# A change to a kernel

A Trainium2 kernel in Tile for eight cores. Each change is traced through the code before it is run; then its result is given, and at the end why.

## The inputs

From the reference program:

~~~python
kernel_name = 'mk_flamingo_gated_d1_seqx_r2_74310a'
~~~

The reference program's inputs, by name, type and shape, before any split over the cores:

~~~text
x: bfloat16 [16, 512, 512]
ctx_1024: bfloat16 [16, 512, 512]
g_xattn: bfloat16 [1]
g_ffn: bfloat16 [1]
L0_ffn_w1: bfloat16 [2048, 512]
L0_ffn_b1: bfloat16 [2048]
L0_ffn_w2: bfloat16 [512, 2048]
L0_ffn_b2: bfloat16 [512]
~~~

## The kernel

This version passes the check below.

~~~python
import concourse.bass as bass
import concourse.tile as tile
from concourse import mybir
from concourse.libnrt import PhysicalAddress, get_dma_mask_from_physical, logical_to_physical_core_id
from concourse.masks import make_identity
F32 = mybir.dt.float32
BF = mybir.dt.bfloat16
F16 = mybir.dt.float16
U16 = mybir.dt.uint16
ALU = mybir.AluOpType
ACTF = mybir.ActivationFunctionType
GROUP8 = [list(range(8))]
SC = 2.0**116
FLOOR = 2.0**-6
EDGE = 16.0 * 1.0325
NT = 8
def input_shard_spec():
    ax = ("core_a", "core_b", "hbm")
    return {
        "x": (ax, None, None),
        "ctx_1024": (ax, None, None),
        "L0_ffn_w1": (ax, None),
        "L0_ffn_w2": (None, ax),
    }
def kernel(tc: tile.TileContext, ins: dict, outs: list) -> None:
    nc = tc.nc
    x_d, c_d = ins["x"], ins["ctx_1024"]
    w1_d, b1_d, w2_d, b2_d = ins["L0_ffn_w1"], ins["L0_ffn_b1"], ins["L0_ffn_w2"], ins["L0_ffn_b2"]
    out_d = outs[0]
    pid = nc.sync.partition_id()
    from contextlib import ExitStack
    with ExitStack() as st:
        cp = st.enter_context(tc.sbuf_pool(name="const", bufs=1))
        wk = st.enter_context(tc.sbuf_pool(name="work", bufs=2))
        ps = st.enter_context(tc.psum_pool(name="ps", bufs=1))
        xb = cp.tile([128, NT, 512], BF, name="xb")
        cb = cp.tile([128, NT, 512], BF, name="cb")
        w1n = cp.tile([128, 2, 512], BF, name="w1n")
        w2n = cp.tile([128, 4, 256], BF, name="w2n")
        xv = x_d.rearrange("b (i p) d -> p (b i) d", p=128)
        cv = c_d.rearrange("b (i p) d -> p (b i) d", p=128)
        gn = cp.tile([128, 2], BF, name="gn")
        b1n = cp.tile([16, 128], BF, name="b1n")
        b2n = cp.tile([128, 512], BF, name="b2n")
        nc.sync.dma_start(out=xb[:, 0:1], in_=xv[:, 0:1])
        nc.sync.dma_start(out=cb[:, 0:2], in_=cv[:, 0:2])
        nc.sync.dma_start(out=xb[:, 1:2], in_=xv[:, 1:2])
        nc.sync.dma_start(out=w1n[:], in_=w1_d.rearrange("(h p) d -> p h d", p=128))
        nc.sync.dma_start(out=w2n[:], in_=w2_d.rearrange("(c p) h -> p c h", p=128))
        nc.sync.dma_start(out=b1n[:], in_=b1_d.rearrange("(c p) -> c p", p=128))
        nc.sync.dma_start(out=gn[:, 0:1], in_=ins["g_xattn"][:].partition_broadcast(128))
        nc.sync.dma_start(out=gn[:, 1:2], in_=ins["g_ffn"][:].partition_broadcast(128))
        nc.sync.dma_start(out=cb[:, 2:3], in_=cv[:, 2:3])
        nc.sync.dma_start(out=xb[:, 2:4], in_=xv[:, 2:4])
        nc.sync.dma_start(out=cb[:, 3:5], in_=cv[:, 3:5])
        nc.sync.dma_start(out=b2n[:], in_=b2_d[:].partition_broadcast(128))
        nc.sync.dma_start(out=xb[:, 4:8], in_=xv[:, 4:8])
        nc.sync.dma_start(out=cb[:, 5:8], in_=cv[:, 5:8])
        ident = cp.tile([128, 128], BF, name="ident")
        make_identity(nc, ident[:])
        tri = cp.tile([128, 2, 128], BF, name="tri")
        nc.gpsimd.memset(tri[:], 1.0)
        nc.gpsimd.affine_select(out=tri[:, 0], in_=tri[:, 0], compare_op=ALU.is_ge, fill=0.0, base=0,
                                pattern=[[-1, 128]], channel_multiplier=1)
        nc.gpsimd.affine_select(out=tri[:, 1], in_=tri[:, 1], compare_op=ALU.is_ge, fill=0.0, base=0,
                                pattern=[[1, 128]], channel_multiplier=-1)
        mhalf = cp.tile([128, 1], F32, name="mhalf")
        nc.gpsimd.memset(mhalf[:], -0.5)
        tg = cp.tile([128, 2], F32, name="tg")
        nc.scalar.activation(tg[:], gn[:], ACTF.Tanh)
        bq = cp.tile([128, 512], F16, name="bq")
        vv = cp.tile([128, NT, 16, 33], BF, name="vv")
        nc.gpsimd.memset(vv[:, :, :, 32:33], 1.0)
        w1m = cp.tile([128, 4, 256], BF, name="w1m")
        w2m = cp.tile([128, 2, 512], BF, name="w2m")
        w1a = cp.tile([128, 8, 4, 256], BF, name="w1a")
        w2a = cp.tile([128, 8, 2, 512], BF, name="w2a")
        b1s = cp.tile([128, 16], F32, name="b1s")
        w2t = cp.tile([128, 2, 512], BF, name="w2t")
        w2s = cp.tile([128, 1024], BF, name="w2s")
        w2g = cp.tile([128, 1024], BF, name="w2g")
        qT = cp.tile([128, 4, NT * 128], BF, name="qT")
        kT = cp.tile([128, 4, NT * 128], BF, name="kT")
        rv = [cp.tile([128, 7, 512], BF, name=f"rv{t}") for t in range(NT)]
        ov = out_d.rearrange("(r b) (i p) d -> b i p r d", b=2, p=128)
        scale = 1.0 / 32.0**0.5
        V, G, A, P = nc.vector, nc.gpsimd, nc.scalar, nc.tensor
        def tpose(dst, src, tag="tp", bufs=1, eng="v"):
            t = ps.tile([128, 4, 128], BF, name=tag, bufs=bufs)
            for k, s in enumerate(src):
                P.transpose(t[:, k], s, ident[:])
            if eng == "v":
                V.tensor_copy(dst, t[:])
            else:
                A.activation(dst, t[:], ACTF.Copy)
        def norm(src, tag):
            s6 = wk.tile([128, 6], F32, name="s6" + tag)
            mv = wk.tile([128, 2], F32, name="mv" + tag)
            rs = wk.tile([128, 1], F32, name="rs" + tag)
            xh = wk.tile([128, 512], BF, name="xh" + tag)
            V.bn_stats(s6[:], src)
            V.bn_aggr(mv[:], s6[:])
            G.tensor_scalar(rs[:], mv[:, 1:2], 1e-5, None, op0=ALU.add)
            G.tensor_tensor(rs[:], rs[:], mhalf[:], op=ALU.pow)
            V.tensor_scalar(xh[:], src, mv[:, 0:1], rs[:], op0=ALU.subtract, op1=ALU.mult)
            return xh
        def kprep(t, tag="tp", bufs=1, eng="v"):
            tpose(kT[:, :, t * 128:(t + 1) * 128], [cb[:, t, k * 128:(k + 1) * 128] for k in range(4)], tag, bufs, eng)
            V.tensor_copy(vv[:, t, :, 0:32], cb[:, t].rearrange("p (h e) -> p h e", h=16))
        def qprep(t, tag="tp", bufs=1, eng="v"):
            xh = norm(xb[:, t], "q")
            tpose(qT[:, :, t * 128:(t + 1) * 128], [xh[:, k * 128:(k + 1) * 128] for k in range(4)], tag, bufs, eng)
        def keys(t):
            lo, hi = (t // 4) * 4, (t // 4) * 4 + 3
            return [j for j in (t - 1, t, t + 1) if lo <= j <= hi]
        pt, at, x1, xT, hq, f2, ob, fl = {}, {}, {}, {}, {}, {}, {}, {}
        def S(t, kc):
            js = keys(t)
            n = len(js)
            s = ps.tile([128, 4, 512], F32, name="s", bufs=1)
            for jj, j in enumerate(js):
                for hh in range(4):
                    P.matmul(s[:, hh, jj * 128:(jj + 1) * 128],
                             lhsT=kT[32 * hh:32 * hh + 32, kc, j * 128:(j + 1) * 128],
                             rhs=qT[32 * hh:32 * hh + 32, kc, t * 128:(t + 1) * 128],
                             start=True, stop=True, tile_position=(32 * hh, 0))
            p = wk.tile([128, 4, 3, 128], BF, name="p", bufs=4)
            pt[t, kc] = p
            A.activation(p[:, :, 0:n], s[:].rearrange("p h (j q) -> p h j q", j=4)[:, :, 0:n], ACTF.Exp, scale=scale)
            if js[0] < t:
                G.affine_select(out=p[:, :, 0], in_=p[:, :, 0], compare_op=ALU.is_ge, fill=0.0, base=0,
                                pattern=[[0, 4], [-1, 128]], channel_multiplier=1)
            if js[-1] > t:
                G.affine_select(out=p[:, :, n - 1], in_=p[:, :, n - 1], compare_op=ALU.is_ge, fill=0.0, base=0,
                                pattern=[[0, 4], [1, 128]], channel_multiplier=-1)
        def AV(t, kc):
            js = keys(t)
            n = len(js)
            if kc == 0:
                at[t] = wk.tile([128, 512], F32, name="att")
            p = pt.pop((t, kc))
            av = ps.tile([128, 4, 33], F32, name="tp", bufs=1)
            for hh in range(4):
                for jj, j in enumerate(js):
                    P.matmul(av[:, hh], lhsT=p[:, hh, jj], rhs=vv[:, j, kc * 4 + hh], start=jj == 0, stop=jj == n - 1)
            rc = wk.tile([128, 4], F32, name="rc")
            V.reciprocal(rc[:], av[:, :, 32])
            V.scalar_tensor_tensor(at[t][:, kc * 128:(kc + 1) * 128].rearrange("p (h e) -> p h e", h=4), av[:, :, 0:32],
                                   tg[:, 0:1], rc[:].unsqueeze(2).broadcast_to([128, 4, 32]), op0=ALU.mult, op1=ALU.mult)
        def res1(t):
            x1[t] = wk.tile([128, 512], F32, name="x1", bufs=4)
            G.tensor_tensor(x1[t][:], at.pop(t)[:], xb[:, t], op=ALU.add)
            fl[t] = norm(x1[t][:], "f")
        def TP(t):
            xT[t] = wk.tile([128, 4, 128], BF, name="xT")
            xh = fl.pop(t)
            tpose(xT[t][:], [xh[:, c * 128:(c + 1) * 128] for c in range(4)])
        def F1(t, pc):
            if pc == 0:
                hq[t] = wk.tile([128, 16, 128], BF, name="hq")
            hb = wk.tile([128, 4, 128], BF, name="hb", bufs=3)
            f = ps.tile([128, 4, 128], F32, name="f1", bufs=2)
            for c in range(4):
                hc = pc * 4 + c
                for k in range(4):
                    P.matmul(f[:, c], lhsT=w1a[:, hc // 2, k, (hc % 2) * 128:(hc % 2) * 128 + 128], rhs=xT[t][:, k],
                             start=k == 0, stop=k == 3)
            for c in range(4):
                A.activation(hb[:, c], f[:, c], ACTF.Relu, bias=b1s[:, pc * 4 + c:pc * 4 + c + 1], scale=SC)
            fl[t, pc] = hb
        def Q(t, pc):
            hb = fl.pop((t, pc))
            hg = wk.tile([128, 512], BF, name="hg")
            b, g = hb[:].rearrange("p a b -> p (a b)"), hg[:]
            q = hq[t][:, pc * 4:pc * 4 + 4].rearrange("p a b -> p (a b)")
            V.tensor_scalar(g, b, SC * FLOOR, EDGE, op0=ALU.max, op1=ALU.mult)
            V.tensor_scalar(g.bitcast(U16), g.bitcast(U16), 0x7F80, 0x0040, op0=ALU.bitwise_and, op1=ALU.bitwise_or)
            V.tensor_tensor(q, b, g, op=ALU.add)
            V.tensor_tensor(q, q, g, op=ALU.subtract)
        def F2(t, pc):
            if pc == 0:
                f2[t] = ps.tile([128, 512], F32, name="f2", bufs=1)
            for hc in range(pc * 4, pc * 4 + 4):
                P.matmul(f2[t][:], lhsT=hq[t][:, hc], rhs=w2a[:, hc // 2, hc % 2], start=hc == 0, stop=hc == 15)
        def fin(t):
            o16 = wk.tile([128, 512], F16, name="o16")
            V.tensor_tensor(o16[:], f2.pop(t)[:], bq[:], op=ALU.add)
            ob[t] = wk.tile([128, 512], BF, name="ob", bufs=4)
            V.scalar_tensor_tensor(ob[t][:], o16[:], tg[:, 1:2], x1[t][:], op0=ALU.mult, op1=ALU.add)
        def send(cc, t):
            for arm in tc.SwitchCoreId([mybir.EngineType.Pool], n=256):
                rank = arm.logical % 8
                base = arm.logical - rank
                phys = [logical_to_physical_core_id(base + r, arm.node_id_4) % 128 for r in range(8)]
                me = int(arm) % 128
                if rank:
                    dst = PhysicalAddress.from_phys(phys[0], node_id=arm.node_id_4)
                    cc.remote_dma(rv[t][:, rank - 1], ob[t][:], remote_sem=cc.sems[t], pid=dst.pnc,
                                  routing_id=dst.rid, dma_engine_mask=get_dma_mask_from_physical(me, phys[0]))
                else:
                    if t == 0:
                        cc.wait_entry_barrier(synchronizes=[])
                    n = sum(bin(get_dma_mask_from_physical(p, me)).count("1") for p in phys[1:])
                    cc.wait_inc(cc.sems[t], n, acquire=[rv[t][:]])
            b, i = t // 4, t % 4
            nc.sync.dma_start(out=ov[b, i, :, 0], in_=ob[t][:])
            nc.sync.dma_start(out=ov[b, i, :, 1:8], in_=rv[t][:], cond=pid < 1, cond_hint=False)
        ET = mybir.EngineType
        order = {ET.PE, ET.Activation, ET.DVE, ET.Pool}
        with tc.manual_schedule(engines=order):
            kprep(0, "f1", 2, "a")
            kprep(1, "f1", 2, "a")
            qprep(0)
            S(0, 0)
            for h in range(2):
                tpose(w1m[:, :, h * 128:(h + 1) * 128], [w1n[:, h, k * 128:(k + 1) * 128] for k in range(4)], "f1", 2)
        with tc.collective(replica_groups=GROUP8, shared_outs=[w1a[:], w2a[:]], sems=2) as cc:
            with tc.manual_schedule(engines=order):
                n1 = cc.remote_dma_broadcast_einops(w1a[:].rearrange("p r k f -> p r (k f)"),
                                                    w1m[:].rearrange("p k f -> p (k f)"),
                                                    remote_sem=cc.sems[0], repeat="R p f -> S p R f")
                cc.wait_inc(cc.sems[0], n1, acquire=[w1a[:]])
                S(0, 1)
                for h in range(2):
                    tpose(w2t[:, h].rearrange("p (k c) -> p k c", k=4),
                          [w2n[:, k, h * 128:(h + 1) * 128] for k in range(4)], "f2", 1)
                w2f = w2t[:].rearrange("p a b -> p (a b)")
                V.tensor_scalar(w2s[:], w2f, SC, None, op0=ALU.mult)
                V.tensor_scalar(w2g[:].bitcast(U16), w2f.bitcast(U16), 0x7FFF, None, op0=ALU.bitwise_and)
                V.tensor_scalar(w2g[:], w2g[:], FLOOR, SC * EDGE, op0=ALU.max, op1=ALU.mult)
                V.tensor_scalar(w2g[:].bitcast(U16), w2g[:].bitcast(U16), 0x7F80, 0x0040,
                                op0=ALU.bitwise_and, op1=ALU.bitwise_or)
                V.tensor_tensor(w2s[:], w2s[:], w2g[:], op=ALU.add)
                V.tensor_tensor(w2s[:], w2s[:], w2g[:], op=ALU.subtract)
                V.tensor_scalar(w2m[:].rearrange("p a b -> p (a b)"), w2s[:], 1.0 / SC, 1.0 / SC,
                                op0=ALU.mult, op1=ALU.mult)
                n2 = cc.remote_dma_broadcast_einops(w2a[:].rearrange("p r k f -> p r (k f)"),
                                                    w2m[:].rearrange("p k f -> p (k f)"),
                                                    remote_sem=cc.sems[1], repeat="R p f -> S p R f")
                cc.wait_inc(cc.sems[1], n2, acquire=[w2a[:]])
        with tc.collective(replica_groups=GROUP8, shared_outs=[r[:] for r in rv], sems=NT) as cc:
            with tc.manual_schedule(engines=order):
                A.activation(tg[:], gn[:], ACTF.Tanh)
                b1p = ps.tile([128, 16], BF, name="tp", bufs=1)
                P.transpose(b1p[:], b1n[:], ident[0:16, 0:16])
                V.tensor_scalar(b1s[:], b1p[:], SC, None, op0=ALU.mult)
                AV(0, 0)
                S(0, 2)
                qprep(1, "f2", 1, "a")
                AV(0, 1)
                S(0, 3)
                kprep(2, "f2", 1, "a")
                AV(0, 2)
                S(1, 0)
                AV(0, 3)
                res1(0)
                S(1, 1)
                AV(1, 0)
                kprep(3, "f1", 2)
                TP(0)
                S(1, 2)
                AV(1, 1)
                V.tensor_copy(bq[:], b2n[:])
                S(1, 3)
                qprep(2, "f2", 1)
                for t in range(NT):
                    a, c, d = t + 1, t + 2, t + 3
                    F1(t, 0)
                    if a < NT:
                        AV(a, 2)
                    F1(t, 1)
                    Q(t, 0)
                    if a < NT:
                        AV(a, 3)
                        res1(a)
                    F1(t, 2)
                    Q(t, 1)
                    F1(t, 3)
                    Q(t, 2)
                    if c < NT:
                        S(c, 0)
                    F2(t, 0)
                    Q(t, 3)
                    if a < NT:
                        TP(a)
                    if c < NT:
                        S(c, 1)
                    F2(t, 1)
                    if d < NT:
                        qprep(d)
                    if c < NT:
                        S(c, 2)
                        AV(c, 0)
                    F2(t, 2)
                    if d + 1 < NT:
                        kprep(d + 1)
                    if c < NT:
                        S(c, 3)
                        AV(c, 1)
                    F2(t, 3)
                    fin(t)
                    send(cc, t)
~~~

## The check

Each version is built for the chip and then run in the instruction-level simulator with its race detector on. The run must end, and the outputs must be finite and agree with the reference within bounds. A version can fail by a data race, a semaphore race, a deadlock, NaN or inf, wrong values, a read of memory that it has not written, or a refusal by the build. The simulator fills memory that was never written with NaN and refuses most reads of bytes that still belong to an earlier tile. Tile gives a tile its slot at its first write; tiles of one tag take their slots in the order in which the code first writes them, while other ready work may be reordered; a deadlock over slots is found when the kernel is built. The race detector takes semaphore waits and drains, with what follows from them, as order. Queue order serves between TensorE's matmuls and transposes, except in the row-tile case below; on another engine it does not order a compute instruction's write after an earlier compute instruction's read, whatever the distance. It also counts as data races, when nothing orders them, two engines on one PSUM bank and 32-partition quadrant, reads included; two matmuls from different row tiles of one tiling mode into one bank and quadrant; and two Pool instructions in which different Q7 cores both read or both write the same 16 partitions, the cores being counted from each operand's start partition. A wait on an engine's compute instruction covers its earlier compute instructions. Most reads of SBUF or PSUM bytes last written under another tensor's name are refused, padding included.

## Change 1, to the kernel above

~~~diff
--- before.py
+++ after.py
@@ -17,8 +17,6 @@
 def input_shard_spec():
     ax = ("core_a", "core_b", "hbm")
     return {
-        "x": (ax, None, None),
-        "ctx_1024": (ax, None, None),
         "L0_ffn_w1": (ax, None),
         "L0_ffn_w2": (None, ax),
     }
@@ -37,37 +35,32 @@
         cb = cp.tile([128, NT, 512], BF, name="cb")
         w1n = cp.tile([128, 2, 512], BF, name="w1n")
         w2n = cp.tile([128, 4, 256], BF, name="w2n")
-        xv = x_d.rearrange("b (i p) d -> p (b i) d", p=128)
-        cv = c_d.rearrange("b (i p) d -> p (b i) d", p=128)
+        xv = x_d[bass.ds(pid * 2, 2)].rearrange("b (i p) d -> p (b i) d", p=128)
+        cv = c_d[bass.ds(pid * 2, 2)].rearrange("b (i p) d -> p (b i) d", p=128)
         gn = cp.tile([128, 2], BF, name="gn")
         b1n = cp.tile([16, 128], BF, name="b1n")
         b2n = cp.tile([128, 512], BF, name="b2n")
+        nc.sync.dma_start(out=w1n[:], in_=w1_d.rearrange("(h p) d -> p h d", p=128))
         nc.sync.dma_start(out=xb[:, 0:1], in_=xv[:, 0:1])
         nc.sync.dma_start(out=cb[:, 0:2], in_=cv[:, 0:2])
         nc.sync.dma_start(out=xb[:, 1:2], in_=xv[:, 1:2])
-        nc.sync.dma_start(out=w1n[:], in_=w1_d.rearrange("(h p) d -> p h d", p=128))
-        nc.sync.dma_start(out=w2n[:], in_=w2_d.rearrange("(c p) h -> p c h", p=128))
-        nc.sync.dma_start(out=b1n[:], in_=b1_d.rearrange("(c p) -> c p", p=128))
         nc.sync.dma_start(out=gn[:, 0:1], in_=ins["g_xattn"][:].partition_broadcast(128))
         nc.sync.dma_start(out=gn[:, 1:2], in_=ins["g_ffn"][:].partition_broadcast(128))
+        nc.sync.dma_start(out=w2n[:], in_=w2_d.rearrange("(c p) h -> p c h", p=128))
         nc.sync.dma_start(out=cb[:, 2:3], in_=cv[:, 2:3])
         nc.sync.dma_start(out=xb[:, 2:4], in_=xv[:, 2:4])
+        nc.sync.dma_start(out=b1n[:], in_=b1_d.rearrange("(c p) -> c p", p=128))
         nc.sync.dma_start(out=cb[:, 3:5], in_=cv[:, 3:5])
         nc.sync.dma_start(out=b2n[:], in_=b2_d[:].partition_broadcast(128))
         nc.sync.dma_start(out=xb[:, 4:8], in_=xv[:, 4:8])
         nc.sync.dma_start(out=cb[:, 5:8], in_=cv[:, 5:8])
+        mhalf = cp.tile([128, 1], F32, name="mhalf")
+        nc.gpsimd.memset(mhalf[:], -0.5)
         ident = cp.tile([128, 128], BF, name="ident")
         make_identity(nc, ident[:])
-        tri = cp.tile([128, 2, 128], BF, name="tri")
-        nc.gpsimd.memset(tri[:], 1.0)
-        nc.gpsimd.affine_select(out=tri[:, 0], in_=tri[:, 0], compare_op=ALU.is_ge, fill=0.0, base=0,
-                                pattern=[[-1, 128]], channel_multiplier=1)
-        nc.gpsimd.affine_select(out=tri[:, 1], in_=tri[:, 1], compare_op=ALU.is_ge, fill=0.0, base=0,
-                                pattern=[[1, 128]], channel_multiplier=-1)
-        mhalf = cp.tile([128, 1], F32, name="mhalf")
-        nc.gpsimd.memset(mhalf[:], -0.5)
         tg = cp.tile([128, 2], F32, name="tg")
-        nc.scalar.activation(tg[:], gn[:], ACTF.Tanh)
+        warm = cp.tile([128, 1], F32, name="warm")
+        nc.scalar.activation(warm[:], mhalf[:], ACTF.Tanh)
         bq = cp.tile([128, 512], F16, name="bq")
         vv = cp.tile([128, NT, 16, 33], BF, name="vv")
         nc.gpsimd.memset(vv[:, :, :, 32:33], 1.0)
@@ -85,35 +78,34 @@
         ov = out_d.rearrange("(r b) (i p) d -> b i p r d", b=2, p=128)
         scale = 1.0 / 32.0**0.5
         V, G, A, P = nc.vector, nc.gpsimd, nc.scalar, nc.tensor
-        def tpose(dst, src, tag="tp", bufs=1, eng="v"):
+        rcs = cp.tile([128, NT, 16], F32, name="rcs")
+        def keys(t):
+            lo, hi = (t // 4) * 4, (t // 4) * 4 + 3
+            return [j for j in (t - 1, t, t + 1) if lo <= j <= hi]
+        live = {}
+        def tp(src, tag="tp", bufs=1):
             t = ps.tile([128, 4, 128], BF, name=tag, bufs=bufs)
             for k, s in enumerate(src):
                 P.transpose(t[:, k], s, ident[:])
-            if eng == "v":
-                V.tensor_copy(dst, t[:])
-            else:
-                A.activation(dst, t[:], ACTF.Copy)
-        def norm(src, tag):
+            return t
+        def cols(a):
+            return [a[:, k * 128:(k + 1) * 128] for k in range(4)]
+        def ln_stats(tag, t, src):
             s6 = wk.tile([128, 6], F32, name="s6" + tag)
             mv = wk.tile([128, 2], F32, name="mv" + tag)
-            rs = wk.tile([128, 1], F32, name="rs" + tag)
-            xh = wk.tile([128, 512], BF, name="xh" + tag)
             V.bn_stats(s6[:], src)
             V.bn_aggr(mv[:], s6[:])
-            G.tensor_scalar(rs[:], mv[:, 1:2], 1e-5, None, op0=ALU.add)
+            live["mv" + tag, t] = mv
+        def ln_rstd(tag, t):
+            rs = wk.tile([128, 1], F32, name="rs" + tag)
+            G.tensor_scalar(rs[:], live["mv" + tag, t][:, 1:2], 1e-5, None, op0=ALU.add)
             G.tensor_tensor(rs[:], rs[:], mhalf[:], op=ALU.pow)
+            live["rs" + tag, t] = rs
+        def ln_apply(tag, t, src):
+            xh = wk.tile([128, 512], BF, name="xh" + tag)
+            mv, rs = live.pop(("mv" + tag, t)), live.pop(("rs" + tag, t))
             V.tensor_scalar(xh[:], src, mv[:, 0:1], rs[:], op0=ALU.subtract, op1=ALU.mult)
-            return xh
-        def kprep(t, tag="tp", bufs=1, eng="v"):
-            tpose(kT[:, :, t * 128:(t + 1) * 128], [cb[:, t, k * 128:(k + 1) * 128] for k in range(4)], tag, bufs, eng)
-            V.tensor_copy(vv[:, t, :, 0:32], cb[:, t].rearrange("p (h e) -> p h e", h=16))
-        def qprep(t, tag="tp", bufs=1, eng="v"):
-            xh = norm(xb[:, t], "q")
-            tpose(qT[:, :, t * 128:(t + 1) * 128], [xh[:, k * 128:(k + 1) * 128] for k in range(4)], tag, bufs, eng)
-        def keys(t):
-            lo, hi = (t // 4) * 4, (t // 4) * 4 + 3
-            return [j for j in (t - 1, t, t + 1) if lo <= j <= hi]
-        pt, at, x1, xT, hq, f2, ob, fl = {}, {}, {}, {}, {}, {}, {}, {}
+            live["xh" + tag, t] = xh
         def S(t, kc):
             js = keys(t)
             n = len(js)
@@ -125,8 +117,12 @@
                              rhs=qT[32 * hh:32 * hh + 32, kc, t * 128:(t + 1) * 128],
                              start=True, stop=True, tile_position=(32 * hh, 0))
             p = wk.tile([128, 4, 3, 128], BF, name="p", bufs=4)
-            pt[t, kc] = p
+            live["p", t, kc] = p
             A.activation(p[:, :, 0:n], s[:].rearrange("p h (j q) -> p h j q", j=4)[:, :, 0:n], ACTF.Exp, scale=scale)
+        def mask(t, kc):
+            js = keys(t)
+            n = len(js)
+            p = live["p", t, kc]
             if js[0] < t:
                 G.affine_select(out=p[:, :, 0], in_=p[:, :, 0], compare_op=ALU.is_ge, fill=0.0, base=0,
                                 pattern=[[0, 4], [-1, 128]], channel_multiplier=1)
@@ -136,58 +132,72 @@
         def AV(t, kc):
             js = keys(t)
             n = len(js)
-            if kc == 0:
-                at[t] = wk.tile([128, 512], F32, name="att")
-            p = pt.pop((t, kc))
+            p = live.pop(("p", t, kc))
             av = ps.tile([128, 4, 33], F32, name="tp", bufs=1)
             for hh in range(4):
                 for jj, j in enumerate(js):
                     P.matmul(av[:, hh], lhsT=p[:, hh, jj], rhs=vv[:, j, kc * 4 + hh], start=jj == 0, stop=jj == n - 1)
-            rc = wk.tile([128, 4], F32, name="rc")
-            V.reciprocal(rc[:], av[:, :, 32])
-            V.scalar_tensor_tensor(at[t][:, kc * 128:(kc + 1) * 128].rearrange("p (h e) -> p h e", h=4), av[:, :, 0:32],
-                                   tg[:, 0:1], rc[:].unsqueeze(2).broadcast_to([128, 4, 32]), op0=ALU.mult, op1=ALU.mult)
+            live["av", t, kc] = av
+        def rcp(t, kc):
+            V.reciprocal(rcs[:, t, kc * 4:kc * 4 + 4], live["av", t, kc][:, :, 32])
+        def evac(t, kc):
+            if kc == 0:
+                live["at", t] = wk.tile([128, 512], F32, name="att")
+            V.scalar_tensor_tensor(live["at", t][:, kc * 128:(kc + 1) * 128].rearrange("p (h e) -> p h e", h=4),
+                                   live.pop(("av", t, kc))[:, :, 0:32], tg[:, 0:1],
+                                   rcs[:, t, kc * 4:kc * 4 + 4].unsqueeze(2).broadcast_to([128, 4, 32]),
+                                   op0=ALU.mult, op1=ALU.mult)
         def res1(t):
-            x1[t] = wk.tile([128, 512], F32, name="x1", bufs=4)
-            G.tensor_tensor(x1[t][:], at.pop(t)[:], xb[:, t], op=ALU.add)
-            fl[t] = norm(x1[t][:], "f")
-        def TP(t):
-            xT[t] = wk.tile([128, 4, 128], BF, name="xT")
-            xh = fl.pop(t)
-            tpose(xT[t][:], [xh[:, c * 128:(c + 1) * 128] for c in range(4)])
+            x1 = wk.tile([128, 512], F32, name="x1", bufs=4)
+            G.tensor_tensor(x1[:], live.pop(("at", t))[:], xb[:, t], op=ALU.add)
+            live["x1", t] = x1
         def F1(t, pc):
-            if pc == 0:
-                hq[t] = wk.tile([128, 16, 128], BF, name="hq")
             hb = wk.tile([128, 4, 128], BF, name="hb", bufs=3)
             f = ps.tile([128, 4, 128], F32, name="f1", bufs=2)
+            xT = live["xT", t]
             for c in range(4):
                 hc = pc * 4 + c
                 for k in range(4):
-                    P.matmul(f[:, c], lhsT=w1a[:, hc // 2, k, (hc % 2) * 128:(hc % 2) * 128 + 128], rhs=xT[t][:, k],
+                    P.matmul(f[:, c], lhsT=w1a[:, hc // 2, k, (hc % 2) * 128:(hc % 2) * 128 + 128], rhs=xT[:, k],
                              start=k == 0, stop=k == 3)
             for c in range(4):
                 A.activation(hb[:, c], f[:, c], ACTF.Relu, bias=b1s[:, pc * 4 + c:pc * 4 + c + 1], scale=SC)
-            fl[t, pc] = hb
-        def Q(t, pc):
-            hb = fl.pop((t, pc))
-            hg = wk.tile([128, 512], BF, name="hg")
-            b, g = hb[:].rearrange("p a b -> p (a b)"), hg[:]
-            q = hq[t][:, pc * 4:pc * 4 + 4].rearrange("p a b -> p (a b)")
-            V.tensor_scalar(g, b, SC * FLOOR, EDGE, op0=ALU.max, op1=ALU.mult)
-            V.tensor_scalar(g.bitcast(U16), g.bitcast(U16), 0x7F80, 0x0040, op0=ALU.bitwise_and, op1=ALU.bitwise_or)
-            V.tensor_tensor(q, b, g, op=ALU.add)
-            V.tensor_tensor(q, q, g, op=ALU.subtract)
+            live["hb", t, pc] = hb
+        def Q(t, pc, n):
+            if pc == 0 and n == 0:
+                live["hq", t] = wk.tile([128, 16, 128], BF, name="hq")
+            b = live["hb", t, pc][:].rearrange("p a b -> p (a b)")
+            q = live["hq", t][:, pc * 4:pc * 4 + 4].rearrange("p a b -> p (a b)")
+            if n == 0:
+                live["hg", t, pc] = wk.tile([128, 512], BF, name="hg")
+            g = live["hg", t, pc][:]
+            if n == 0:
+                V.tensor_scalar(g, b, SC * FLOOR, EDGE, op0=ALU.max, op1=ALU.mult)
+            elif n == 1:
+                V.tensor_scalar(g.bitcast(U16), g.bitcast(U16), 0x7F80, 0x0040, op0=ALU.bitwise_and, op1=ALU.bitwise_or)
+            elif n == 2:
+                V.tensor_tensor(q, b, g, op=ALU.add)
+            else:
+                V.tensor_tensor(q, q, g, op=ALU.subtract)
+                del live["hb", t, pc], live["hg", t, pc]
         def F2(t, pc):
             if pc == 0:
-                f2[t] = ps.tile([128, 512], F32, name="f2", bufs=1)
+                live["f2", t] = ps.tile([128, 512], F32, name="f2", bufs=1)
             for hc in range(pc * 4, pc * 4 + 4):
-                P.matmul(f2[t][:], lhsT=hq[t][:, hc], rhs=w2a[:, hc // 2, hc % 2], start=hc == 0, stop=hc == 15)
-        def fin(t):
-            o16 = wk.tile([128, 512], F16, name="o16")
-            V.tensor_tensor(o16[:], f2.pop(t)[:], bq[:], op=ALU.add)
-            ob[t] = wk.tile([128, 512], BF, name="ob", bufs=4)
-            V.scalar_tensor_tensor(ob[t][:], o16[:], tg[:, 1:2], x1[t][:], op0=ALU.mult, op1=ALU.add)
+                P.matmul(live["f2", t][:], lhsT=live["hq", t][:, hc], rhs=w2a[:, hc // 2, hc % 2],
+                         start=hc == 0, stop=hc == 15)
+        def o16(t):
+            o = wk.tile([128, 512], F16, name="o16")
+            V.tensor_tensor(o[:], live.pop(("f2", t))[:], bq[:], op=ALU.add)
+            live["o", t] = o
+        def fin(t, eng):
+            ob = wk.tile([128, 512], BF, name="ob", bufs=4)
+            eng.scalar_tensor_tensor(ob[:], live.pop(("o", t))[:], tg[:, 1:2], live.pop(("x1", t))[:],
+                                     op0=ALU.mult, op1=ALU.add)
+            live["ob", t] = ob
         def send(cc, t):
+            ob = live.pop(("ob", t))
+            sem = cc.sems[2 + t]
             for arm in tc.SwitchCoreId([mybir.EngineType.Pool], n=256):
                 rank = arm.logical % 8
                 base = arm.logical - rank
@@ -195,108 +205,170 @@
                 me = int(arm) % 128
                 if rank:
                     dst = PhysicalAddress.from_phys(phys[0], node_id=arm.node_id_4)
-                    cc.remote_dma(rv[t][:, rank - 1], ob[t][:], remote_sem=cc.sems[t], pid=dst.pnc,
+                    cc.remote_dma(rv[t][:, rank - 1], ob[:], remote_sem=sem, pid=dst.pnc,
                                   routing_id=dst.rid, dma_engine_mask=get_dma_mask_from_physical(me, phys[0]))
                 else:
-                    if t == 0:
+                    if t == 0 and ENTRY:
                         cc.wait_entry_barrier(synchronizes=[])
                     n = sum(bin(get_dma_mask_from_physical(p, me)).count("1") for p in phys[1:])
-                    cc.wait_inc(cc.sems[t], n, acquire=[rv[t][:]])
+                    cc.wait_inc(sem, n, acquire=[rv[t][:]])
             b, i = t // 4, t % 4
-            nc.sync.dma_start(out=ov[b, i, :, 0], in_=ob[t][:])
+            nc.sync.dma_start(out=ov[b, i, :, 0], in_=ob[:])
             nc.sync.dma_start(out=ov[b, i, :, 1:8], in_=rv[t][:], cond=pid < 1, cond_hint=False)
+        w2f = w2t[:].rearrange("p a b -> p (a b)")
+        w2q = [
+            lambda: V.tensor_scalar(w2s[:], w2f, SC, None, op0=ALU.mult),
+            lambda: V.tensor_scalar(w2g[:].bitcast(U16), w2f.bitcast(U16), 0x7FFF, None, op0=ALU.bitwise_and),
+            lambda: V.tensor_scalar(w2g[:], w2g[:], FLOOR, SC * EDGE, op0=ALU.max, op1=ALU.mult),
+            lambda: V.tensor_scalar(w2g[:].bitcast(U16), w2g[:].bitcast(U16), 0x7F80, 0x0040,
+                                    op0=ALU.bitwise_and, op1=ALU.bitwise_or),
+            lambda: V.tensor_tensor(w2s[:], w2s[:], w2g[:], op=ALU.add),
+            lambda: V.tensor_tensor(w2s[:], w2s[:], w2g[:], op=ALU.subtract),
+            lambda: V.tensor_scalar(w2m[:].rearrange("p a b -> p (a b)"), w2s[:], 1.0 / SC, 1.0 / SC,
+                                    op0=ALU.mult, op1=ALU.mult),
+        ]
+        def kcopy(t, p, eng):
+            if eng is A:
+                A.activation(kT[:, :, t * 128:(t + 1) * 128], p[:], ACTF.Copy)
+            else:
+                V.tensor_copy(kT[:, :, t * 128:(t + 1) * 128], p[:])
+        def vcopy(t):
+            V.tensor_copy(vv[:, t, :, 0:32], cb[:, t].rearrange("p (h e) -> p h e", h=16))
         ET = mybir.EngineType
-        order = {ET.PE, ET.Activation, ET.DVE, ET.Pool}
-        with tc.manual_schedule(engines=order):
-            kprep(0, "f1", 2, "a")
-            kprep(1, "f1", 2, "a")
-            qprep(0)
-            S(0, 0)
-            for h in range(2):
-                tpose(w1m[:, :, h * 128:(h + 1) * 128], [w1n[:, h, k * 128:(k + 1) * 128] for k in range(4)], "f1", 2)
-        with tc.collective(replica_groups=GROUP8, shared_outs=[w1a[:], w2a[:]], sems=2) as cc:
-            with tc.manual_schedule(engines=order):
-                n1 = cc.remote_dma_broadcast_einops(w1a[:].rearrange("p r k f -> p r (k f)"),
-                                                    w1m[:].rearrange("p k f -> p (k f)"),
-                                                    remote_sem=cc.sems[0], repeat="R p f -> S p R f")
-                cc.wait_inc(cc.sems[0], n1, acquire=[w1a[:]])
-                S(0, 1)
-                for h in range(2):
-                    tpose(w2t[:, h].rearrange("p (k c) -> p k c", k=4),
-                          [w2n[:, k, h * 128:(h + 1) * 128] for k in range(4)], "f2", 1)
-                w2f = w2t[:].rearrange("p a b -> p (a b)")
-                V.tensor_scalar(w2s[:], w2f, SC, None, op0=ALU.mult)
-                V.tensor_scalar(w2g[:].bitcast(U16), w2f.bitcast(U16), 0x7FFF, None, op0=ALU.bitwise_and)
-                V.tensor_scalar(w2g[:], w2g[:], FLOOR, SC * EDGE, op0=ALU.max, op1=ALU.mult)
-                V.tensor_scalar(w2g[:].bitcast(U16), w2g[:].bitcast(U16), 0x7F80, 0x0040,
-                                op0=ALU.bitwise_and, op1=ALU.bitwise_or)
-                V.tensor_tensor(w2s[:], w2s[:], w2g[:], op=ALU.add)
-                V.tensor_tensor(w2s[:], w2s[:], w2g[:], op=ALU.subtract)
-                V.tensor_scalar(w2m[:].rearrange("p a b -> p (a b)"), w2s[:], 1.0 / SC, 1.0 / SC,
-                                op0=ALU.mult, op1=ALU.mult)
-                n2 = cc.remote_dma_broadcast_einops(w2a[:].rearrange("p r k f -> p r (k f)"),
-                                                    w2m[:].rearrange("p k f -> p (k f)"),
-                                                    remote_sem=cc.sems[1], repeat="R p f -> S p R f")
-                cc.wait_inc(cc.sems[1], n2, acquire=[w2a[:]])
-        with tc.collective(replica_groups=GROUP8, shared_outs=[r[:] for r in rv], sems=NT) as cc:
-            with tc.manual_schedule(engines=order):
-                A.activation(tg[:], gn[:], ACTF.Tanh)
-                b1p = ps.tile([128, 16], BF, name="tp", bufs=1)
-                P.transpose(b1p[:], b1n[:], ident[0:16, 0:16])
-                V.tensor_scalar(b1s[:], b1p[:], SC, None, op0=ALU.mult)
-                AV(0, 0)
-                S(0, 2)
-                qprep(1, "f2", 1, "a")
-                AV(0, 1)
-                S(0, 3)
-                kprep(2, "f2", 1, "a")
-                AV(0, 2)
-                S(1, 0)
-                AV(0, 3)
-                res1(0)
-                S(1, 1)
-                AV(1, 0)
-                kprep(3, "f1", 2)
-                TP(0)
-                S(1, 2)
-                AV(1, 1)
-                V.tensor_copy(bq[:], b2n[:])
-                S(1, 3)
-                qprep(2, "f2", 1)
-                for t in range(NT):
-                    a, c, d = t + 1, t + 2, t + 3
-                    F1(t, 0)
-                    if a < NT:
-                        AV(a, 2)
-                    F1(t, 1)
-                    Q(t, 0)
-                    if a < NT:
-                        AV(a, 3)
-                        res1(a)
-                    F1(t, 2)
-                    Q(t, 1)
-                    F1(t, 3)
-                    Q(t, 2)
-                    if c < NT:
-                        S(c, 0)
-                    F2(t, 0)
-                    Q(t, 3)
-                    if a < NT:
-                        TP(a)
-                    if c < NT:
-                        S(c, 1)
-                    F2(t, 1)
-                    if d < NT:
-                        qprep(d)
-                    if c < NT:
-                        S(c, 2)
-                        AV(c, 0)
-                    F2(t, 2)
-                    if d + 1 < NT:
-                        kprep(d + 1)
-                    if c < NT:
-                        S(c, 3)
-                        AV(c, 1)
-                    F2(t, 3)
-                    fin(t)
-                    send(cc, t)
+        ENTRY = False
+        with tc.collective(replica_groups=GROUP8, shared_outs=[w1a[:], w2a[:]] + [r[:] for r in rv], sems=2 + NT) as cc, \
+                tc.manual_schedule(engines={ET.PE, ET.Activation, ET.DVE, ET.Pool}):
+            pw = [tp(cols(w1n[:, h]), "f1", 2) for h in range(2)]
+            V.tensor_copy(w1m[:, :, 0:128], pw[0][:])
+            A.activation(w1m[:, :, 128:256], pw[1][:], ACTF.Copy)
+            ln_stats("q", 0, xb[:, 0])
+            ln_rstd("q", 0)
+            n1 = cc.remote_dma_broadcast_einops(w1a[:].rearrange("p r k f -> p r (k f)"),
+                                                w1m[:].rearrange("p k f -> p (k f)"),
+                                                remote_sem=cc.sems[0], repeat="R p f -> S p R f")
+            ln_apply("q", 0, xb[:, 0])
+            k0, k1 = tp(cols(cb[:, 0]), "f2"), tp(cols(cb[:, 1]), "f1", 2)
+            kcopy(0, k0, A)
+            kcopy(1, k1, V)
+            q0 = tp(cols(live.pop(("xhq", 0))[:]))
+            A.activation(qT[:, :, 0:128], q0[:], ACTF.Copy)
+            ln_stats("q", 1, xb[:, 1])
+            ln_rstd("q", 1)
+            vcopy(0)
+            vcopy(1)
+            A.activation(tg[:], gn[:], ACTF.Tanh)
+            def w2prep(h):
+                p = tp([w2n[:, k, h * 128:(h + 1) * 128] for k in range(4)], "f1", 2)
+                V.tensor_copy(w2t[:, h].rearrange("p (k c) -> p k c", k=4), p[:])
+            for t in range(-2, NT + 1):
+                a, c, d, e, p = t + 1, t + 2, t + 3, t + 4, t - 1
+                f = 0 <= t < NT
+                def ok(u):
+                    return 0 <= u < NT
+                for pc in range(4):
+                    if f:
+                        F1(t, pc)
+                    pv = (a, pc + 2) if pc < 2 else (c, pc - 2)
+                    if ("av",) + pv in live:
+                        rcp(*pv)
+                    if pc == 0:
+                        if ok(t - 2):
+                            o16(t - 2)
+                        if ("av",) + pv in live:
+                            evac(*pv)
+                        if ok(p):
+                            Q(p, 3, 0)
+                        if ok(d) and d > 0:
+                            ln_apply("q", d, xb[:, d])
+                        if ok(p):
+                            Q(p, 3, 1)
+                            Q(p, 3, 2)
+                            Q(p, 3, 3)
+                        if ok(t - 2):
+                            fin(t - 2, G)
+                    if pc == 1:
+                        tq = tp(cols(live.pop(("xhq", d))[:])) if ok(d) else None
+                        if f:
+                            Q(t, 0, 0)
+                        if ("av",) + pv in live:
+                            evac(*pv)
+                            res1(a)
+                        if f:
+                            Q(t, 0, 1)
+                        if ok(d):
+                            V.tensor_copy(qT[:, :, d * 128:(d + 1) * 128], tq[:])
+                        if f:
+                            Q(t, 0, 2)
+                            Q(t, 0, 3)
+                        if ok(a):
+                            ln_stats("f", a, live["x1", a][:])
+                    if pc == 2:
+                        tk = tp(cols(cb[:, e])) if ok(e) else None
+                        if ok(a):
+                            ln_rstd("f", a)
+                        if f:
+                            Q(t, 1, 0)
+                        if ("av",) + pv in live:
+                            evac(*pv)
+                        if f:
+                            Q(t, 1, 1)
+                        if ok(e):
+                            kcopy(e, tk, V)
+                        if f:
+                            Q(t, 1, 2)
+                        if ok(e):
+                            vcopy(e)
+                        if f:
+                            Q(t, 1, 3)
+                        if ok(a):
+                            ln_apply("f", a, live["x1", a][:])
+                    if pc == 3:
+                        tx = tp(cols(live.pop(("xhf", a))[:])) if ok(a) else None
+                        if f:
+                            Q(t, 2, 0)
+                        if ("av",) + pv in live:
+                            evac(*pv)
+                        if f:
+                            Q(t, 2, 1)
+                        if ok(a):
+                            live["xT", a] = wk.tile([128, 4, 128], BF, name="xT")
+                            V.tensor_copy(live["xT", a][:], tx[:])
+                        if f:
+                            Q(t, 2, 2)
+                            Q(t, 2, 3)
+                        if ok(e) and e > 1:
+                            ln_stats("q", e, xb[:, e])
+                    if ok(c):
+                        S(c, pc)
+                        mask(c, pc)
+                    if pc == 3 and ok(e) and e > 1:
+                        ln_rstd("q", e)
+                    if ok(p):
+                        F2(p, pc)
+                    nx = (a, 3) if pc == 0 else (c, pc - 1)
+                    if ("p",) + nx in live:
+                        AV(*nx)
+                    if pc == 2 and ok(t - 2):
+                        send(cc, t - 2)
+                    if t == -2 and pc in (1, 2):
+                        w2prep(pc - 1)
+                    if t == -2 and pc == 3:
+                        for j in w2q[:3]:
+                            j()
+                    if t == -1 and pc == 0:
+                        for j in w2q[3:]:
+                            j()
+                        n2 = cc.remote_dma_broadcast_einops(w2a[:].rearrange("p r k f -> p r (k f)"),
+                                                            w2m[:].rearrange("p k f -> p (k f)"),
+                                                            remote_sem=cc.sems[1], repeat="R p f -> S p R f")
+                    if t == -1 and pc == 1:
+                        b1p = ps.tile([128, 16], BF, name="f1", bufs=2)
+                        P.transpose(b1p[:], b1n[:], ident[0:16, 0:16])
+                        V.tensor_scalar(b1s[:], b1p[:], SC, None, op0=ALU.mult)
+                        V.tensor_copy(bq[:], b2n[:])
+                    if t == -1 and pc == 2:
+                        cc.wait_inc(cc.sems[0], n1, acquire=[w1a[:]])
+                        cc.wait_inc(cc.sems[1], n2, acquire=[w2a[:]])
+            o16(7)
+            fin(7, V)
+            send(cc, 7)
~~~

### Trace

1. The diff, hunk by hunk.
   - `input_shard_spec` drops `x` and `ctx_1024`. `xv`, `cv` become `x_d[bass.ds(pid * 2, 2)]`, with `pid` from `nc.sync.partition_id()`.
   - Loads on `nc.sync` are reordered, `tri` goes, `mhalf` moves up, and `warm` replaces the first `tg` activation.
   - `tpose`, `norm`, `kprep`, `qprep` split into `tp`, `ln_*`, `kcopy`, `vcopy`; `rcs` replaces `rc`; state moves to `live`.
   - `mask`, `rcp`, `evac`, `Q(t, pc, n)`, `o16`, `fin(t, eng)` are split out. `fin` runs on `G` except for tile 7.
   - `send` uses `cc.sems[2 + t]`, and the entry barrier sits under `ENTRY = False`.
   - One collective replaces two, with `sems=2 + NT`; the loop runs t from -2 to 8 with tags `tp`(1), `f1`(2), `f2`(1), `s`(1).

2. PSUM banks: `s` is 4×512 fp32 = 8 KiB, four banks; `tp` one, `f1` two, `f2` one. The total is 8, unchanged. The new `b1p` under `f1` is smaller than its bank.

3. SBUF growth: `rcs` is 512 bytes, `warm` 4 padded, while `tri` (512) and `rc` leave. Work tags are unchanged in depth. Growth is negligible.

4. Inputs: full `x` has 16 batches, and `ds(pid*2, 2)` gives two of 512 rows, hence 8 tiles. The old spec sharded axis 0 over eight cores, and `out_d` uses `(r b)` with b=2, so core r takes batches 2r, 2r+1. The dynamic offset is used only by `nc.sync` DMAs, the engine that produced `pid`. Values agree.

5. Is `tg` written before `evac`? `A.activation(tg[:], gn[:], ACTF.Tanh)` stands before the loop; the first `evac` is (0,0) in t=-1, pc=2 or earlier. Closed by program order and Tile's dependencies.

6. Prologue, slots by hand. `pw` takes both `f1` slots, and both are evacuated before `k1` takes one. `k0` takes `f2`, `q0` takes `tp`; `kcopy(0)`, `kcopy(1)` and the `qT` copy release them. `ln_stats("q",1)` and `ln_rstd` leave `mvq`,1 live for `ln_apply`.

7. t=-2: a=-1, c=0, d=1, e=2, p=-3. At pc=0, `d > 0` so `ln_apply("q",1)` runs; `S(0,0)`, mask; `nx`=(a,3)=(-1,3) is absent. At pc=1 `tq` takes `tp`, copied to `qT` tile 1; `S(0,1)`; `nx`=(0,0) gives `AV(0,0)` on `tp`; `w2prep(0)` on `f1`. At pc=2 `pv`=(0,0): `rcp`. Then `tk = tp(cols(cb[:, 2]))` is written in `tp` by PE before `evac(0,0)` is issued on DVE.

8. Question: does that `tk` write deadlock, with `tp` having one slot that `av` (0,0) holds until `evac`? PE's transpose waits for the DVE's `evac`. DVE order is `rcp`, `evac(0,0)`, then `kcopy(2, tk)`. `evac` needs only `av`, `tg`, `rcs`, so it runs, then `tk` is filled. No cycle. The builder's view must cope with `tile()` code order: the slot is taken at first write, whose release depends on an accessor traced later. Under `manual_schedule` the engines keep program order per engine, and the passing code listed every reader of a `tp` tile before the next `tp` write.

9. Is that a build-time problem? The release of `av` needs DVE `evac`, emitted after the `tk` transposes in trace order, but on another engine. `manual_schedule` keeps per-engine order; DVE's `evac` depends on no PE instruction from the `tk` transposes on. So the scheduler can issue `evac`, release, and then issue the transposes. The same shape occurs at pc=1 (`tq` before `evac` of (a,3)) and pc=3 (`tx` before `evac(c,1)`). Each has its `evac` ahead of the copy of the new tile on DVE, so none cycles.

10. pc=1 for t=0: `tq` needs `xhq`,3 from `ln_apply` at pc=0, on DVE. The `tp` slot is held by `AV(1,3)` from pc=0; DVE does `rcp(1,3)`, `Q(0,0,0)`, `evac(1,3)`, `res1` on Pool, then the `qT` copy. `Q(0,0,0)` needs `hb` (0,0), from Relu after `F1(0,0)`, earlier on PE. Closed.

11. pc=3: `tx` needs `xhf`, from `ln_apply("f", a)` at the end of pc=2 on DVE, behind `Q(t,1,3)`. That chain needs `x1`(a), Pool `ln_rstd`, and `F1(t,1)`. The `tp` slot held by `AV(c,1)`? At pc=2 `nx`=(c,1), so `AV(c,1)` is queued before; its `p` came at pc=1. `evac(c,1)` precedes the `xT` copy. Closed.

12. `f2`: `F2(p,0)` at iteration t takes `f2`; the previous holder, tile p-1=t-2, is read by `o16(t-2)` at pc=0 before, on DVE. `o16` needs `F2(t-2,3)`, from iteration t-1. Closed. `k0` released `f2` earlier.

13. `hq` bufs=2: `Q(t,0,0)` calls `tile()`, first write is `Q(t,0,2)` at pc=1. Holder t-2 was last read by `F2(t-2,3)` in iteration t-1. `F2(t-1,3)` at pc=3 reads `Q(p,3,3)` written at pc=0 of t. Closed. `hb` bufs=3: at t, pc=2 the fourth of a run waits on `Q(t,0,1..2)`, pc=1. `hg` bufs=2: `Q(p,3,·)` finishes before `Q(t,0,0)`. Closed.

14. `p` bufs=4: `S(c,0)` at pc=0 precedes `AV(a,3)` of the same pc. Live then: (a,3), plus (c,0); few. `x1` bufs=4: tile t-2 is released by `fin(t-2)` at pc=0; `res1(a)` at pc=1 allocates a. Live t-1, t, a: three. `xT` bufs=2: a replaces a-2=t-1, read in iteration t-1. `mvq`, `rsq` bufs=2: `e` written at pc=3, `d` consumed at pc=0 of that trip. `att`: `evac(c,0)` at pc=2, a's read at pc=1. `o16` bufs=2 and `ob` bufs=4 serve.

15. Final trips: t=7: a=8, `ok(p)` for 6, `o16(5)`, `fin(5,G)`, `send(5)`. t=8: f false, `Q(7,3,·)`, `F2(7,·)`, `o16(6)`, `send(6)`; after it `o16(7)`, `fin(7,V)`, `send(7)`. `live` keys exist: `hb`,7,3 and `hg` are consumed there. `live.pop(("x1",7))` exists; `xT`,7 came at t=6.

16. `fin(t-2, G)`: Pool `scalar_tensor_tensor` with SBUF operands `o16`, `tg`, `x1`. No PSUM. Pool neighbours are elementwise from partition 0 over 128 lanes, so each core stays on its own 16 partitions. Legal by memory.

17. Removed entry barrier: could a peer write `rv[0]` on rank 0 before it is ready? `rv` tiles are never written earlier and are listed in `shared_outs` of the same collective. A sender reaches `send(0)` only after `F2(0,·)`, hence after `cc.wait_inc(cc.sems[0], n1)`, which counts all ranks' broadcasts, so rank 0 has entered and its broadcast passed the collective's own entry. Semaphores 2..9 are separate per tile. The order follows from n1 and n2.

18. The moved `wait_inc` stands at t=-1, pc=2, while the first reads of `w1a` are `F1(0,0)` at t=0. On Pool it follows `mask(0,0..3)` and `mask(1,0..2)`; `res1(0)` was at pc=1, and `ln_rstd("f",0)` precedes the wait. The two broadcasts are also on Pool, issued before. For these two counts no peer waits on anything behind a wait. Closed.

19. `w2q[:3]` reads `w2t`, written by `w2prep` at pc 1 and 2 of t=-2; the rest run at t=-1, pc=0 before `n2`. `b1s` precedes `F1`. `vcopy(e)` for e=2 precedes `AV(1,·)`, whose keys reach tile 2; `S(1,0)` at t=-1 reads `kT` 0..2, written at t=-2.

20. Weighing: the riskiest access is the single-slot `tp` tile written before its predecessor's `evac` in code order, closed by the DVE order `rcp`, `evac`, copy. The missing entry barrier is closed by the all-rank wait on `cc.sems[0]`. No fault was met; the forecast is a pass, with residual doubt over slots and the Pool form of `scalar_tensor_tensor`.

Verdict before the run: it passes the check (chance of passing: 66 in 100).

### Result

The version was refused by the build.

~~~text
ValueError: I-1076: Engine Pool is invalid for TensorScalarPtr instruction. Must be DVE. A scalar_tensor_tensor runs only on the Vector engine (DVE), and the compiler refuses the program. Use nc.vector.scalar_tensor_tensor
~~~

## Why change 1 failed

Another version passed the same check. Against the failing version:

~~~diff
--- before.py
+++ after.py
@@ -285,7 +285,7 @@
                             Q(p, 3, 2)
                             Q(p, 3, 3)
                         if ok(t - 2):
-                            fin(t - 2, G)
+                            fin(t - 2, V)
                     if pc == 1:
                         tq = tp(cols(live.pop(("xhq", d))[:])) if ok(d) else None
                         if f:
~~~

The message names the fault: a `scalar_tensor_tensor` was issued on Pool, and that operation (`TensorScalarPtr` in the message) must run on DVE. The rule comes from the message.

The change gave `fin` an engine argument, `def fin(t, eng)`, with the body `eng.scalar_tensor_tensor(ob[:], ...)`. In the pc == 0 block the call is `fin(t - 2, G)`, and `G` is bound to `nc.gpsimd`. The guard `if ok(t - 2)` first holds at t = 2, so tile 0 already builds the illegal instruction; trips t = 2 to 8 issue it for tiles 0 to 6. Only `fin(7, V)` was legal. The refusal depends on no schedule and no value.

The kernel before the change had the same arithmetic as `V.scalar_tensor_tensor(ob[t][:], ...)`, so the Vector engine protected it there. The compute that its code put on Pool by name was `G.tensor_tensor`, `G.tensor_scalar`, `affine_select` and `memset`. In the changed version `evac` also uses `V`, leaving `fin` as the only Pool use of this operation.

The repair writes `fin(t - 2, V)`. It removes the illegal instruction itself, so it cures the fault. The operands and the result stay the same.

On a chip. The build refuses this version, so no program exists and nothing reaches a chip.

The trace in hindsight. Step 16 went wrong. It met the exact line and closed it with "No PSUM" and "Legal by memory": memory and the cores' partitions were checked, but not whether Pool has the operation. Step 20 still named "the Pool form of `scalar_tensor_tensor`" as doubt and forecast a pass. The printed code shows every earlier `scalar_tensor_tensor` on `V`; the move to `G` was new and called for an engine check.

Other steps slipped. Step 18 treats `cc.wait_inc` as a wait on Pool, and step 17 as a wait that the sender itself passes; by default it executes nothing itself and holds later accesses of the `acquire=` buffers. For step 17 the order still comes through F1's reads of `w1a`. Step 5 places the first `evac` only loosely, at t=-1, pc=2 "or earlier"; by step 7's own trip it is t=-2, pc=2. Step 13 says `F2(t-1,3)` reads `Q(p,3,3)`, written at pc=0 of trip t; with p = t-1 that is consistent. Its hand-over for `hb` is wrong, though: with three slots, the tile of pc=2 takes, from t = 1 on, the slot of `hb` (t-1,3), last read by `Q(t-1,3,2)` at pc=0, and `hb` (t,0), last read by `Q(t,0,2)`, is replaced only at pc=3. Step 19 says that `kT` 0..2 is written at t=-2; `kcopy(0, k0, A)` and `kcopy(1, k1, V)` write tiles 0 and 1 before the loop, and only tile 2 is written in that trip. The passing neighbour supports the conclusion of steps 8 to 15 that no slot deadlocks.

To carry over. When a change moves an operation to another engine, check that this engine has the operation at all, apart from whether it can reach the operands' memory; `scalar_tensor_tensor` is refused on Pool.
